# A change to a kernel

A Trainium2 kernel in raw Bass. Each change is traced through the code before it is run; then its result is given, and at the end why.

## The inputs

From the reference program:

~~~python
kernel_name = 'mk_conv_preact_d1_conv_nhwc512_f459be'
_drawn_inputs = setup_inputs
def setup_inputs(seed: int = 0):
    np.random.seed(seed)
    _w = jnp.asarray
    def _rec_inputs():
        import jax
        import jax.numpy as jnp
        _gk = jax.random.key(seed)
        x = -0.000125 + 0.9999 * jax.random.normal(jax.random.fold_in(_gk, 1), (16, 64, 64, 512), jnp.float32)
        return x
    x = _rec_inputs()
    def _L0_conv_setup():
        import jax, jax.numpy as jnp
        import numpy as np
        B, H, W, C = (16, 64, 64, 512)
        C2 = C // 2
        LN_EPS = 0.001
        key = jax.random.key(seed)
        ks = jax.random.split(key, 8)
        s = 0.02
        return {'x': jax.random.normal(ks[0], (B, H, W, C), dtype=jnp.float32), 'ch_wv_w': jax.random.normal(ks[1], (C, C2), dtype=jnp.float32) * s, 'ch_wv_b': jnp.zeros((C2,), jnp.float32), 'ch_wq_w': jax.random.normal(ks[2], (C, 1), dtype=jnp.float32) * s, 'ch_wq_b': jnp.zeros((1,), jnp.float32), 'ch_wz_w': jax.random.normal(ks[3], (C2, C), dtype=jnp.float32) * s, 'ch_wz_b': jnp.zeros((C,), jnp.float32), 'ln_gamma': jnp.ones((C,), jnp.float32), 'ln_beta': jnp.zeros((C,), jnp.float32), 'sp_wv_w': jax.random.normal(ks[4], (C, C2), dtype=jnp.float32) * s, 'sp_wv_b': jnp.zeros((C2,), jnp.float32), 'sp_wq_w': jax.random.normal(ks[5], (C, C2), dtype=jnp.float32) * s, 'sp_wq_b': jnp.zeros((C2,), jnp.float32)}
    _L0_conv_all = _L0_conv_setup()
    _L0_conv_in = {k: v for k, v in _L0_conv_all.items() if k in ('ch_wv_w', 'ch_wv_b', 'ch_wq_w', 'ch_wq_b', 'ch_wz_w', 'ch_wz_b', 'ln_gamma', 'ln_beta', 'sp_wv_w', 'sp_wv_b', 'sp_wq_w', 'sp_wq_b', )}
    del _L0_conv_all
    return {
        "x": x,
        "L0_conv_ch_wv_w": _L0_conv_in["ch_wv_w"],
        "L0_conv_ch_wv_b": _L0_conv_in["ch_wv_b"],
        "L0_conv_ch_wq_w": _L0_conv_in["ch_wq_w"],
        "L0_conv_ch_wq_b": _L0_conv_in["ch_wq_b"],
        "L0_conv_ch_wz_w": _L0_conv_in["ch_wz_w"],
        "L0_conv_ch_wz_b": _L0_conv_in["ch_wz_b"],
        "L0_conv_ln_gamma": _L0_conv_in["ln_gamma"],
        "L0_conv_ln_beta": _L0_conv_in["ln_beta"],
        "L0_conv_sp_wv_w": _L0_conv_in["sp_wv_w"],
        "L0_conv_sp_wv_b": _L0_conv_in["sp_wv_b"],
        "L0_conv_sp_wq_w": _L0_conv_in["sp_wq_w"],
        "L0_conv_sp_wq_b": _L0_conv_in["sp_wq_b"],
    }
def setup_inputs(seed=0):
    import zlib
    import numpy as np
    out = dict(_drawn_inputs(seed))
    spreads = {'L0_conv_ch_wv_b': (0.0, 1.134),
     'L0_conv_ch_wz_b': (0.0, 0.345),
     'L0_conv_ln_gamma': (1.0, 0.6),
     'L0_conv_ln_beta': (0.0, 0.8),
     'L0_conv_sp_wv_b': (0.0, 2.0),
     'L0_conv_sp_wq_b': (0.0, 2.0)}
    factors = {'L0_conv_ch_wv_w': 8.0,
     'L0_conv_ch_wq_w': 8.0,
     'L0_conv_sp_wv_w': 25.089,
     'L0_conv_sp_wq_w': 64.0}
    for name, (base, spread) in spreads.items():
        noise = np.random.default_rng([zlib.crc32(name.encode()), seed]).standard_normal(out[name].shape)
        drawn = base * np.exp(spread * noise) if base else spread * noise
        out[name] = jnp.asarray(drawn.astype(out[name].dtype))
    for name, factor in factors.items():
        out[name] = (out[name] * factor).astype(out[name].dtype)
    return out
~~~

## The kernel

This version passes the check below. Parts that the changes do not touch are left out, as marked.

~~~python
from contextlib import ExitStack
import concourse.bass as bass
from concourse import mybir
F32 = mybir.dt.float32
BF16 = mybir.dt.bfloat16
ALU = mybir.AluOpType
ACT = mybir.ActivationFunctionType
AX = mybir.AxisListType
P = 128
IMAGES, TOKENS, C = 16, 64 * 64, 512
TILES = TOKENS // P
J = C // P
D = C // 2
H = D // P
GROUP = 16
BLOCK = 64
# ... lines 17 to 19 left out
QUADS = TILES // QUAD
CHUNKS = TILES // CHUNK
PART = 16
PARTS = (0, PART, TILES)
SHARED = 6
DVE_DOTS = TILES - SHARED
STRIPS = 4
SW = P // STRIPS
GN_EPS, LN_EPS = 1e-5, 1e-3
EVENTS = (
# ... lines 30 to 38 stand in the diff
class Image:
    def __init__(self, b, slot, use):
        self.b, self.slot, self.use = b, slot, use
    def at(self, count, n):
        return self.b * count + n
def comes(value):
    return not isinstance(value, int) or value > 0
def image(i, off):
    return Image(i * 2 + off, off % 2, i + off // 2)
def build(nc, x, w, out):
    ctx = ExitStack()
    with ctx:
        def sb(name, shape, dt=F32):
            return ctx.enter_context(nc.sbuf_tensor(name, shape, dt))
        def sem(name):
            return ctx.enter_context(nc.semaphore(name))
        xs = sb("xs", [P, 2, TILES, C])
        stage = sb("stage", [P, 2, CHUNK, C])
        shiftb = sb("shiftb", [P, 4, C])
        q_junk = sb("q_junk", [P, 2, C], BF16)
        t_junk = sb("t_junk", [P, 2, C], BF16)
        partial = sb("partial", [P, C])
        diag = sb("diag", [P, J, P])
        u_row = sb("u_row", [P, 2, C])
        w_row = sb("w_row", [P, 2, C])
        wvz = sb("wvz", [P, J, C])
# ... lines 65 to 67 left out
        wv2t = sb("wv2t", [P, H, C])
        ident = sb("ident", [P, P])
        ident_block = sb("ident_block", [P, BLOCK])
        ones = sb("ones", [P, P])
        block16 = sb("block16", [P, P])
        sel = sb("sel", [P, 2])
        wq_col = sb("wq_col", [P, J])
        bv_col = sb("bv_col", [P, H])
# ... lines 76 to 78 left out
        bv2_col = sb("bv2_col", [P, H])
# ... lines 80 to 90 left out
        qdot = sb("qdot", [P, TILES])
        logit = sb("logit", [P, TILES])
# ... lines 93 to 101 left out
        prob = sb("prob", [P, TILES])
# ... lines 103 to 106 left out
        pool_y = sb("pool_y", [P, J])
# ... lines 108 to 118 left out
        zden = sb("zden", [P, J])
        cw = sb("cw", [P, J])
        ucol = sb("ucol", [P, J])
        wcol = sb("wcol", [P, J])
        ycent = sb("ycent", [P, J])
        ymean = sb("ymean", [P, J])
        qrow = sb("qrow", [1, D])
        qmax = sb("qmax", [1, 1])
# ... lines 127 to 136 stand in the diff
        tden = sb("tden", [P, TILES])
        gate = sb("gate", [P, 2, TILES])
        halves = sb("halves", [P, J])
        def bank(name):
            return ctx.enter_context(nc.psum_tensor(name, [P, C], F32))
        gram_ps = bank("gram_ps")
        sum_ps = bank("sum_ps")
        weighted_ps = bank("weighted_ps")
        wq_ps = bank("wq_ps")
        v_ps = bank("v_ps")
        small = bank("small")
        part_ps = (weighted_ps, wq_ps)
        part_sums = (diag[:].rearrange("p j c -> p (j c)"), partial[:])
        w_diag = partial[:].rearrange("p (j c) -> p j c", c=P)
        gain_ps = [bank("gain0"), bank("gain1")]
        ev = {name: sem(name) for name in EVENTS + PART_EVENTS}
# ... lines 153 to 174 left out
        added = sem("added")
# ... lines 176 to 178 left out
        wv_t = stage[:, 0, 0:H, :]
        wz = stage[:, 0, H:2 * H, :]
        block = ctx.enter_context(nc.Block())
        def phases(engine, phase):
# ... lines 183 to 186 left out
            last = IMAGES - 1
            phase(image(last // 2, 0), image(last // 2, 1), None)
        LAST = image((IMAGES - 1) // 2, 1)
        @block.sync
        def _(sp):
            def load(img, q):
                tiles = slice(q * QUAD, (q + 1) * QUAD)
                if not (isinstance(img.b, int) and img.b < 2):
                    sp.wait_ge(scaled, img.at(TILES, QUAD * (q + 1) - 2 * TILES))
                sp.dma_start(xs[:, img.slot, tiles, :],
                             xv[bass.ds(img.b, 1), :, tiles, :].rearrange("o p t c -> (o p) t c")
                             ).then_inc(loaded[img.slot][q], 16)
            def store(img, k):
                sp.wait_ge(added, img.at(TILES, (k + 1) * CHUNK))
                sp.dma_start(ov[bass.ds(img.b, 1), :, k * CHUNK:(k + 1) * CHUNK, :].rearrange("o p t c -> (o p) t c"),
                             stage[:, k % 2, :, :]).then_inc(stored[k % 2], 16)
            def phase(prev, cur, nxt):
                def loads(lo, hi):
                    if nxt:
                        for q in range(lo, hi):
                            load(nxt, q)
                def stores(lo, hi):
# ... lines 209 to 216 stand in the diff
                stores(3, 4)
            for dst, src in ((wq_col, w["ch_wq_w"]), (bv_col, w["ch_wv_b"]), (bz_col, w["ch_wz_b"]),
                             (gamma, w["ln_gamma"]), (beta, w["ln_beta"]), (bv2_col, w["sp_wv_b"]),
                             (bq2_row, w["sp_wq_b"].rearrange("(o d) -> o d", o=1)),
                             (bq, w["ch_wq_b"].rearrange("(o d) -> o d", o=1).to_broadcast([P, 1]))):
                sp.dma_start(dst[:], src).then_inc(vectors_in, 16)
            for q in range(QUADS):
# ... lines 224 to 227 left out
            sp.dma_start(wv2t[:], w["sp_wv_w_t"].rearrange("(h p) c -> p h c", p=P)).then_inc(spatial_in, 16)
            phases(sp, phase)
            for k in range(CHUNKS):
                store(LAST, k)
# ... lines 232 to 234 left out
        def _(pool):
            nc.gpsimd.memset(ident[:], 0.0).then_inc(made, 1)
            nc.gpsimd.memset(ones[:], 1.0).then_inc(made, 1)
            nc.gpsimd.memset(block16[:], 1.0 / GROUP).then_inc(made, 1)
            nc.gpsimd.memset(sel[:, 0:1], 1.0 / (SW * TOKENS)).then_inc(made, 1)
            nc.gpsimd.memset(sel[:, 1:2], 1.0 / SW).then_inc(made, 1)
# ... lines 241 to 243 left out
            nc.gpsimd.affine_select(out=ident[:], in_=ident[:], compare_op=ALU.not_equal, fill=1.0, base=0,
                                    pattern=[[-1, P]], channel_multiplier=1).then_inc(made, 1)
            blocks = block16[:].rearrange("p (g e) -> p g e", e=GROUP)
            nc.gpsimd.affine_select(out=blocks, in_=blocks, compare_op=ALU.is_ge, fill=0.0, base=0,
# ... lines 248 to 250 left out
            nc.gpsimd.affine_select(out=blocks, in_=blocks, compare_op=ALU.is_ge, fill=0.0, base=GROUP - 1,
                                    pattern=[[GROUP, P // GROUP], [0, GROUP]], channel_multiplier=-1
                                    ).then_inc(made, 1)
            def add(img, lo, hi):
                for t in range(lo, hi):
                    pool.wait_ge(scaled, img.at(TILES, t + 1))
                    pool.wait_ge(gain_done, img.at(TILES, t + 1))
                    dst = stage[:, t // CHUNK % 2, t % CHUNK, :]
                    nc.gpsimd.tensor_tensor(dst, dst, shiftb[:, t % 4, :], ALU.add).then_inc(added, 1)
# ... lines 260 to 270 stand in the diff
                nc.gpsimd.tensor_tensor(rs[:, img.slot, :], var[:], halves[:], ALU.pow).then_inc(ev["rs"], 1)
            def layer_power(img):
                pool.wait_ge(ev["z_var"], img.b + 1)
# ... lines 274 to 293 stand in the diff
                for t in range(lo, hi):
                    s = gate[:, img.slot, t:t + 1]
                    if t % CHUNK == 0:
                        act.wait_ge(gate_done, img.at(CHUNKS, t // CHUNK + 1))
                    if comes(img.at(TILES, t - 3)):
                        act.wait_ge(added, img.at(TILES, t - 3))
                    nc.scalar.activation(shiftb[:, t % 4, :], w_row[:, img.slot, :], ACT.Copy, scale=s)
                    if comes(img.at(TILES, t - 1)):
                        act.wait_ge(scaled, img.at(TILES, t - 1))
                    nc.scalar.activation(gain_ps[t % 2][:], u_row[:, img.slot, :], ACT.Identity, scale=s,
                                         bias=1.0).then_inc(gain_done, 1)
# ... lines 305 to 311 stand in the diff
                act.wait_ge(ev["max_neg"], cur.at(2, h + 1))
                c = slice(PARTS[h], PARTS[h + 1])
                nc.scalar.activation(prob[:, c], logit[:, c], ACT.Exp, bias=neg_max[:, h:h + 1],
                                     accum_out=mass[:, h:h + 1]).then_inc(ev["probs"], 1)
            def sums_out(cur, h):
                act.wait_ge(ev["weighted_ps"], cur.at(2, h + 1))
                nc.scalar.activation(part_sums[h], part_ps[h][:], ACT.Copy).then_inc(ev["weighted"], 1)
            def gate_exps(img, k):
                act.wait_ge(t_dotted, img.at(TILES, (k + 1) * CHUNK))
                c = slice(k * CHUNK, (k + 1) * CHUNK)
                nc.scalar.activation(texp[:, c], tdot[:, c], ACT.Exp, scale=-1.0, bias=shift[:]
                                     ).then_inc(gate_exp, 1)
            def stats(img):
# ... lines 325 to 337 stand in the diff
                sums_out(cur, 0)
                probs(cur, 1)
                act.wait_ge(ev["max_lower"], cur.b + 1)
                nc.scalar.activation(factor[:], neg_max[:], ACT.Exp, scale=-1.0, bias=neg_all[:]
# ... lines 342 to 382 stand in the diff
        def _(pe):
            pe.wait_ge(made, CONSTS + 1)
            def gram(img, lo, hi):
                for t in range(lo, hi):
                    if t % QUAD == 0:
                        pe.wait_ge(loaded[img.slot][t // QUAD], img.use * 16 + 16)
                    if t == 0:
# ... lines 390 to 393 left out
                    tile = xs[:, img.slot, t, :]
                    s = (t % STRIPS) * SW
                    nc.tensor.matmul(sum_ps[s:s + SW, :], ones[:, 0:SW], tile, start=t < STRIPS,
                                     stop=t >= TILES - STRIPS)
                    for j in range(J):
                        for e in range(SIDES):
                            cols = tile[:, j * P + e * BLOCK:j * P + (e + 1) * BLOCK]
                            last = nc.tensor.matmul(gram_ps[e * BLOCK:(e + 1) * BLOCK, j * BLOCK:(j + 1) * BLOCK],
                                                    cols, cols, start=t == 0 and j == 0,
                                                    stop=t == TILES - 1 and j == J - 1, skip_group_check=True)
                    if t == TILES - 1:
                        last.then_inc(ev["stat_ps"], 1)
            def row(dst, column_diag):
                return nc.tensor.matmul(dst[:], ones[:], column_diag.rearrange("p j c -> p (j c)"),
                                        start=True, stop=True)
            def pool_part(cur, h):
                pe.wait_ge(ev["weighted"], cur.at(2, h + 1))
                for j in range(J):
                    last = nc.tensor.matmul(part_ps[h][:, j:j + 1], part_sums[h][:, j * P:(j + 1) * P],
                                            sel[:, 1:2], start=True, stop=True)
                last.then_inc(ev["pooled_ps"], 1)
            def stats(img):
                pe.wait_ge(ev["sum_copied"], img.b + 1)
                for j in range(J):
                    last = nc.tensor.matmul(small[:, j:j + 1], partial[:, j * P:(j + 1) * P], sel[:, 0:1],
                                            start=True, stop=True)
                last.then_inc(ev["stat_group_ps"], 1)
                pe.wait_ge(ev["stat_mean"], img.b + 1)
                pe.wait_ge(ev["square_col"], img.b + 1)
                nc.tensor.matmul(small[:, 8:8 + 2 * J], block16[:], stat[:, img.slot, :], start=True,
                                        stop=True).then_inc(ev["stat_group"], 1)
                pe.wait_ge(ev["mwq_col"], img.b + 1)
                nc.tensor.matmul(small[:, 16:17], ones[:], mwq_sum[:], start=True, stop=True)
                pe.wait_ge(ev["wq_diag"], img.b + 1)
                row(wq_ps, diag[:]).then_inc(ev["wq_row"], 1)
            def softmax(cur, h, fill):
# ... lines 430 to 441 stand in the diff
                if h == 1:
                    nc.tensor.matmul(small[:, 62:64], ones[:], mass[:], start=True, stop=True
                                     ).then_inc(ev["mass_ps"], 1)
                lo, hi = PARTS[h], PARTS[h + 1]
                for t in range(lo, hi):
                    s = (t % STRIPS) * SW
                    last = nc.tensor.matmul(part_ps[h][s:s + SW, :], prob[:, t:t + 1].to_broadcast([P, SW]),
                                            xs[:, cur.slot, t, :], start=t < lo + STRIPS, stop=t >= hi - STRIPS)
                last.then_inc(ev["weighted_ps"], 1)
            def columns(dst, weight, rhs, blocks, depth):
                for o in range(blocks):
                    for i in range(depth):
                        last = nc.tensor.matmul(dst[:, o:o + 1], weight[:, i, o * P:(o + 1) * P], rhs[:, i:i + 1],
# ... lines 455 to 469 stand in the diff
                    last = nc.tensor.matmul(small[0:1, D:2 * D], ymean[:, j:j + 1], wq2[:, j, :], start=j == 0,
                                            stop=j == J - 1)
                last.then_inc(ev["q_ps"], 1)
                pe.wait_ge(ev["u_diag"], cur.b + 1)
                row(weighted_ps, diag[:]).then_inc(ev["u_ps"], 1)
                pe.wait_ge(ev["w_diag"], cur.b + 1)
                row(wq_ps, w_diag).then_inc(ev["w_ps"], 1)
                pe.wait_ge(ev["q_inv"], cur.b + 1)
                for h in range(H):
                    last = nc.tensor.matmul(small[:, 40 + h:41 + h], qrow[:, h * P:(h + 1) * P], ainv[:],
# ... lines 480 to 503 stand in the diff
            stats(image(0, 0))
            pe.wait_ge(weights_in, 16 * 2)
            pe.wait_ge(vectors_in, 16 * 8)
            for j in range(J):
                if j >= 2:
                    pe.wait_ge(product, j - 1)
                for h in range(H):
                    last = nc.tensor.matmul(gain_ps[j % 2][:], wv_t[:, h, j * P:(j + 1) * P], wz[:, h, :],
                                            start=h == 0, stop=h == H - 1)
                last.then_inc(product_ps, 1)
            columns(small[:, 52:52 + J], wz, bv_col, J, H).then_inc(bias_ps, 1)
            pe.wait_ge(bias, 2)
            nc.tensor.matmul(small[:, 56:57], ones[:], bvz_sum[:], start=True, stop=True).then_inc(bias_ps, 1)
# ... lines 517 to 519 left out
        def _(dve):
# ... lines 521 to 523 left out
            v.tensor_scalar(bq_part[:], bq[:], 1.0 / P, None, ALU.mult).then_inc(bq_parted, 1)
# ... lines 525 to 528 left out
            def dots(img, lo, hi, row_ps, dst, junk, dotted, count):
                for t in range(lo, hi):
                    if comes(img.at(count, t - 1)):
                        dve.wait_ge(dotted, img.at(count, t - 1))
                    v.tensor_tensor_reduce(out=junk[:, t % 2, :], in0=xs[:, img.slot, t, :], in1=row_ps[:],
                                           scale=1.0, scalar=0.0, op0=ALU.mult, op1=ALU.add,
                                           accum_out=dst[:, t:t + 1]).then_inc(dotted, 1)
            def q_dots(img, lo, hi):
                dots(img, lo, hi, wq_ps, qdot, q_junk, q_dotted, DVE_DOTS)
            def gate_dots(img, lo, hi):
                dots(img, lo, hi, v_ps, tdot, t_junk, t_dotted, TILES)
            def gates(img, k):
                c = slice(k * CHUNK, (k + 1) * CHUNK)
                dve.wait_ge(gate_exp, img.at(CHUNKS, k + 1))
                v.tensor_scalar(tden[:, c], texp[:, c], 1.0, None, ALU.add).then_inc(gate_den, 1)
                dve.wait_ge(gate_den, img.at(CHUNKS, k + 1))
                v.reciprocal(gate[:, img.slot, c], tden[:, c]).then_inc(gate_done, 1)
            def scale(img, lo, hi):
                for t in range(lo, hi):
                    k, r = t // CHUNK, t % CHUNK
                    if r == 0:
                        if comes(img.at(16 * CHUNKS // 2, 16 * (k // 2))):
                            dve.wait_ge(stored[k % 2], img.at(16 * CHUNKS // 2, 16 * (k // 2)))
                    dve.wait_ge(gain_done, img.at(TILES, t + 1))
                    v.tensor_tensor(stage[:, k % 2, r, :], xs[:, img.slot, t, :], gain_ps[t % 2][:],
                                    ALU.mult).then_inc(scaled, 1)
            def part_max(img, h):
                c = slice(PARTS[h], PARTS[h + 1])
                dve.wait_ge(q_dotted, img.at(DVE_DOTS, min(PARTS[h + 1], DVE_DOTS)))
                if h == 1:
                    dve.wait_ge(q_summed, img.at(SHARED, SHARED))
                v.tensor_scalar(logit[:, c], qdot[:, c], small[:, 16:17], None, ALU.add, ALU.max,
                                accum_out=lmax[:, h:h + 1]).then_inc(ev["logits_max"], 1)
                dve.wait_ge(ev["logits_max"], img.at(2, h + 1))
            def whole_max(img, h):
                dve.wait_ge(ev["max_t"], img.at(2, h + 1))
                v.tensor_reduce(one_max[:], small[0:1, P:2 * P], AX.X, ALU.max).then_inc(ev["max_one"], 1)
            def lower_max(img, h):
                dve.wait_ge(ev["max_ps"], img.at(2, h + 1))
                v.tensor_copy(neg_max[:, h:h + 1], small[:, 60:61]).then_inc(ev["max_neg"], 1)
            def diagonal(dst, column, name):
                ins = v.tensor_tensor(dst, ident[:].unsqueeze(1).to_broadcast([P, J, P]),
                                      column.unsqueeze(2).to_broadcast([P, J, P]), ALU.mult)
                ins.then_inc(ev[name], 1)
            def stats(img, cur):
                def fill(dot, tile):
                    if cur:
                        gate_dots(cur, dot[0], dot[1])
                        scale(cur, tile[0], tile[1])
                dve.wait_ge(ev["stat_ps"], img.b + 1)
                for j in range(J):
                    last = v.tensor_tensor_reduce(out=diag[:, j, 0:BLOCK],
                                                  in0=gram_ps[:, j * BLOCK:(j + 1) * BLOCK], in1=ident_block[:],
                                                  scale=1.0 / TOKENS, scalar=0.0, op0=ALU.mult, op1=ALU.add,
# ... lines 583 to 592 stand in the diff
                dve.wait_ge(ev["stat_group_sb"], img.b + 1)
                v.tensor_tensor(m2[:], g[:, 0:J], g[:, 0:J], ALU.mult).then_inc(ev["stat_m2"], 1)
                dve.wait_ge(ev["stat_m2"], img.b + 1)
# ... lines 596 to 602 stand in the diff
                diagonal(diag[:], wqs[:], "wq_diag")
# ... lines 604 to 610 stand in the diff
                        scale(prev, lo, hi)
                def dots_prev(lo, hi):
                    if prev:
# ... lines 614 to 627 stand in the diff
                whole_max(cur, 0)
                q_dots(cur, PART + 2, PART + 4)
# ... lines 630 to 663 stand in the diff
                                       in1=pool_a[:], op0=ALU.mult, op1=ALU.add).then_inc(ev["pooled_n"], 1)
# ... lines 665 to 692 stand in the diff
                v.reciprocal(cw[:], zden[:]).then_inc(ev["cw"], 1)
                dve.wait_ge(ev["cw"], cur.b + 1)
                v.tensor_tensor(ucol[:], cw[:], r, ALU.mult).then_inc(ev["u"], 1)
                dve.wait_ge(ev["u"], cur.b + 1)
                v.tensor_tensor(ymean[:], ycent[:], ucol[:], ALU.mult).then_inc(ev["y_mean"], 1)
# ... lines 698 to 749 stand in the diff
                v.tensor_reduce(wvz_sum[:, j:j + 1], gain_ps[j % 2][:], AX.X, ALU.add).then_inc(product_sum, 1)
                dve.wait_ge(product_sum, j + 1)
                v.tensor_scalar(wvz_mean[:, j:j + 1], wvz_sum[:, j:j + 1], 1.0 / C, None, ALU.mult
                                ).then_inc(product_mean, 1)
                dve.wait_ge(product_mean, j + 1)
                v.tensor_scalar(wvz[:, j, :], gain_ps[j % 2][:], wvz_mean[:, j:j + 1], None, ALU.subtract
                                ).then_inc(product, 1)
            dve.wait_ge(bias_ps, 1)
            v.tensor_tensor(bvz[:], small[:, 52:52 + J], bz_col[:], ALU.add).then_inc(bias, 1)
            dve.wait_ge(bias, 1)
            v.tensor_reduce(bvz_sum[:], bvz[:], AX.X, ALU.add).then_inc(bias, 1)
            dve.wait_ge(bias_ps, 2)
            v.tensor_scalar(bvz_mean[:], small[:, 56:57], 1.0 / C, None, ALU.mult).then_inc(bias, 1)
            dve.wait_ge(bias, 3)
# ... lines 764 to 774 stand in the diff
    import numpy as np
    import concourse.bacc as bacc
    from concourse.bass_utils import run_bass_kernel_spmd as run
    nc = bacc.Bacc("TRN2", target_bir_lowering=False, num_devices=1)
    arrays = {"x": np.ascontiguousarray(inputs["x"])}
    for name in ("ch_wv_b", "ch_wq_w", "ch_wq_b", "ch_wz_w", "ch_wz_b", "ln_gamma", "ln_beta",
                 "sp_wv_b", "sp_wq_w", "sp_wq_b"):
# ... lines 782 to 791 left out
~~~

## The check

Each version is built for the chip and then run in the instruction-level simulator with its race detector on. The run must end, and the outputs must be finite and agree with the reference within bounds. A version can fail by a data race, a semaphore race, a deadlock, NaN or inf, wrong values, a read of memory that it has not written, or a refusal by the build. The simulator fills memory that was never written with NaN and refuses most reads of bytes that still belong to an earlier tile. The race detector takes semaphore waits and drains, with what follows from them, as order. Queue order serves between TensorE's matmuls and transposes, except in the row-tile case below; on another engine it does not order a compute instruction's write after an earlier compute instruction's read, whatever the distance. It also counts as data races, when nothing orders them, two engines on one PSUM bank and 32-partition quadrant, reads included; two matmuls from different row tiles of one tiling mode into one bank and quadrant; and two Pool instructions in which different Q7 cores both read or both write the same 16 partitions, the cores being counted from each operand's start partition. A wait on an engine's compute instruction covers its earlier compute instructions. Most reads of SBUF or PSUM bytes last written under another tensor's name are refused, padding included.

## Change 1, to the kernel above

~~~diff
--- before.py
+++ after.py
@@ -30,9 +30,9 @@
     "sum_copied", "square_col", "stat_ps", "stat_mean", "stat_group_ps", "stat_group", "stat_group_sb", "stat_m2",
     "stat_var", "rs", "wq_col", "mwq_col", "wq_diag", "wq_row", "wq_copied",
     "max_lower", "factor", "mass_ps", "mass_sum", "mass_inv", "part_weight", "pooled_a", "pooled_n", "pooled",
-    "z_ps", "z", "z_sq", "z_var_ps", "z_var", "z_rstd", "z_gamma", "z_beta", "z_exp", "z_den", "cw", "u", "w",
-    "y_cent", "y_mean", "q_ps", "q_row", "q_max", "q_exp", "q_inv", "a_ps", "a", "k_ps", "v_col",
-    "shift_a", "shift_b", "shift_ps", "shift", "v_diag", "v_row", "u_diag", "u_ps", "u_row", "w_diag", "w_ps",
+    "z_row_ps", "z_row", "z_ps", "z", "z_sq", "z_var_ps", "z_var", "z_rstd", "z_gamma", "z_beta", "z_exp", "z_den", "cw", "u", "w",
+    "y_cent", "y_mean", "q_ps", "q_row", "q_max", "q_exp", "q_inv", "a_ps", "a", "k_ps", "a_bias",
+    "shift", "v_row", "u_diag", "u_ps", "u_row", "w_diag", "w_ps",
     "w_row",
 )
 PART_EVENTS = ("logits_max", "max_t", "max_one", "max_ps", "max_neg", "probs", "weighted_ps", "weighted", "pooled_ps")
@@ -127,10 +127,7 @@
         asum = sb("asum", [1, 1])
         ainv = sb("ainv", [1, 1])
         acol = sb("acol", [P, H])
-        kcol = sb("kcol", [P, J])
-        terms = sb("terms", [P, J])
-        vm = sb("vm", [P, 1])
-        vm_ab = sb("vm_ab", [P, 1])
+        a_bias = sb("a_bias", [P, 1])
         shift = sb("shift", [P, 1])
         tdot = sb("tdot", [P, TILES])
         texp = sb("texp", [P, TILES])
@@ -209,8 +206,10 @@
                     if prev:
                         for k in range(lo, hi):
                             store(prev, k)
-                loads(0, 4)
-                stores(0, 2)
+                loads(0, 3)
+                stores(0, 1)
+                loads(3, 4)
+                stores(1, 2)
                 loads(4, 6)
                 stores(2, 3)
                 loads(6, 8)
@@ -260,11 +259,11 @@
             def products(img, prev):
                 pool.wait_ge(ev["wq_copied"], img.b + 1)
                 if prev:
-                    pool.wait_ge(added, prev.at(TILES, 16))
+                    pool.wait_ge(added, prev.at(TILES, 14))
                 for n in range(SHARED):
                     if comes(img.at(SHARED, n - 1)):
                         pool.wait_ge(q_summed, img.at(SHARED, n - 1))
-                    nc.gpsimd.tensor_tensor(shiftb[:, 2 + n % 2, :], xs[:, img.slot, DVE_DOTS + n, :], partial[:],
+                    nc.gpsimd.tensor_tensor(shiftb[:, n % 2, :], xs[:, img.slot, DVE_DOTS + n, :], partial[:],
                                             ALU.mult).then_inc(q_product, 1)
             def group_power(img):
                 pool.wait_ge(ev["stat_var"], img.b + 1)
@@ -274,20 +273,20 @@
                 nc.gpsimd.tensor_tensor(zrstd[:], zvar[:], halves[:, 0:1], ALU.pow).then_inc(ev["z_rstd"], 1)
             def phase(prev, cur, nxt):
                 if prev:
-                    add(prev, 8, 16)
+                    add(prev, 7, 14)
                 products(cur, prev)
                 if prev:
-                    add(prev, 16, 23)
+                    add(prev, 14, 18)
                 layer_power(cur)
                 if prev:
-                    add(prev, 23, 32)
-                add(cur, 0, 5)
+                    add(prev, 18, 32)
+                add(cur, 0, 2)
                 if nxt:
                     group_power(nxt)
-                add(cur, 5, 8)
+                add(cur, 2, 7)
             group_power(image(0, 0))
             phases(pool, phase)
-            add(LAST, 8, 32)
+            add(LAST, 7, 32)
         @block.scalar
         def _(act):
             def gains(img, lo, hi):
@@ -305,7 +304,7 @@
             def product_sums(img, lo, hi):
                 for n in range(lo, hi):
                     act.wait_ge(q_product, img.at(SHARED, n + 1))
-                    part = shiftb[:, 2 + n % 2, :]
+                    part = shiftb[:, n % 2, :]
                     nc.scalar.activation(part, part, ACT.Copy, accum_out=qdot[:, DVE_DOTS + n:DVE_DOTS + n + 1]
                                          ).then_inc(q_summed, 1)
             def probs(cur, h):
@@ -325,13 +324,10 @@
                 act.wait_ge(ev["stat_ps"], img.b + 1)
                 nc.scalar.activation(partial[:], sum_ps[:], ACT.Copy).then_inc(ev["sum_copied"], 1)
             def phase(prev, cur, nxt):
-                if prev:
-                    gate_exps(prev, 2)
-                    gains(prev, 8, 9)
                 act.wait_ge(ev["wq_row"], cur.b + 1)
                 nc.scalar.activation(partial[:], wq_ps[:], ACT.Copy).then_inc(ev["wq_copied"], 1)
                 if prev:
-                    gains(prev, 9, 18)
+                    gains(prev, 8, 16)
                 product_sums(cur, 0, 3)
                 probs(cur, 0)
                 product_sums(cur, 3, SHARED)
@@ -342,41 +338,42 @@
                                      ).then_inc(ev["factor"], 1)
                 if prev:
                     act.wait_ge(q_summed, cur.at(SHARED, SHARED))
-                    gains(prev, 18, 20)
+                    gate_exps(prev, 2)
                 sums_out(cur, 1)
                 if prev:
-                    gains(prev, 20, 24)
-                    gate_exps(prev, 3)
-                    gains(prev, 24, 26)
+                    gains(prev, 16, 18)
+                act.wait_ge(ev["z_row_ps"], cur.b + 1)
+                nc.scalar.activation(partial[:], weighted_ps[:], ACT.Copy).then_inc(ev["z_row"], 1)
+                if prev:
+                    gains(prev, 18, 21)
                 act.wait_ge(ev["z_beta"], cur.b + 1)
                 nc.scalar.activation(zexp[:], zbet[:], ACT.Exp, scale=-1.0).then_inc(ev["z_exp"], 1)
                 if prev:
-                    gains(prev, 26, 28)
+                    gains(prev, 21, 23)
                 act.wait_ge(ev["q_max"], cur.b + 1)
                 nc.scalar.activation(qrow[:], qrow[:], ACT.Exp, bias=qmax[:], accum_out=asum[:]
                                      ).then_inc(ev["q_exp"], 1)
-                if prev:
-                    gains(prev, 28, 29)
                 act.wait_ge(ev["u_ps"], cur.b + 1)
                 nc.scalar.activation(u_row[:, cur.slot, :], weighted_ps[:], ACT.Copy).then_inc(ev["u_row"], 1)
-                if prev:
-                    gains(prev, 29, 30)
                 act.wait_ge(ev["w_ps"], cur.b + 1)
                 nc.scalar.activation(w_row[:, cur.slot, :], wq_ps[:], ACT.Copy).then_inc(ev["w_row"], 1)
                 if prev:
-                    gains(prev, 30, 32)
+                    gains(prev, 23, 24)
+                    gate_exps(prev, 3)
+                    gains(prev, 24, 32)
                 act.wait_ge(ev["shift"], cur.b + 1)
                 gate_exps(cur, 0)
-                gains(cur, 0, 2)
-                gate_exps(cur, 1)
-                gains(cur, 2, 5)
+                gains(cur, 0, 3)
                 if nxt:
                     stats(nxt)
-                gains(cur, 5, 8)
+                gains(cur, 3, 6)
+                gate_exps(cur, 1)
+                gains(cur, 6, 8)
             stats(image(0, 0))
             phases(act, phase)
+            gains(LAST, 8, 12)
             gate_exps(LAST, 2)
-            gains(LAST, 8, 15)
+            gains(LAST, 12, 15)
             gate_exps(LAST, 3)
             gains(LAST, 15, 32)
         @block.tensor
@@ -430,12 +427,12 @@
                 pe.wait_ge(ev["logits_max"], cur.at(2, h + 1))
                 nc.tensor.transpose(small[0:1, P:2 * P], lmax[:, h:h + 1], ident[:]).then_inc(ev["max_t"], 1)
                 if h == 0:
-                    fill(11, 12)
+                    fill(8, 9)
                 pe.wait_ge(ev["max_one"], cur.at(2, h + 1))
                 nc.tensor.matmul(small[:, 60:61], neg_row[:], one_max[:], start=True, stop=True
                                  ).then_inc(ev["max_ps"], 1)
                 if h == 0:
-                    fill(12, 13)
+                    fill(9, 10)
                 else:
                     pool_part(cur, 0)
                 pe.wait_ge(ev["probs"], cur.at(2, h + 1))
@@ -455,15 +452,24 @@
                                                 start=i == 0, stop=i == depth - 1)
                 return last
             def channel(cur, fill):
-                fill(14, 15)
+                fill(10, 11)
                 pool_part(cur, 1)
-                fill(15, 16)
                 pe.wait_ge(ev["pooled"], cur.b + 1)
-                columns(small[:, 28:28 + J], wvz, pool_y, J, J).then_inc(ev["z_ps"], 1)
+                for i in range(J):
+                    last = nc.tensor.matmul(weighted_ps[i * SW:(i + 1) * SW, :],
+                                            pool_y[:, i:i + 1].to_broadcast([P, SW]), wvz[:, i, :],
+                                            start=True, stop=True)
+                last.then_inc(ev["z_row_ps"], 1)
+                fill(11, 12)
+                pe.wait_ge(ev["z_row"], cur.b + 1)
+                for j in range(J):
+                    last = nc.tensor.matmul(small[:, 28 + j:29 + j], partial[:, j * P:(j + 1) * P], sel[:, 1:2],
+                                            start=True, stop=True)
+                last.then_inc(ev["z_ps"], 1)
                 pe.wait_ge(ev["z_sq"], cur.b + 1)
                 nc.tensor.matmul(small[:, 36:37], ones[:], zsq[:], start=True, stop=True
                                  ).then_inc(ev["z_var_ps"], 1)
-                fill(16, 17)
+                fill(12, 14)
             def spatial(cur, fill):
                 pe.wait_ge(ev["y_mean"], cur.b + 1)
                 for j in range(J):
@@ -480,24 +486,23 @@
                                             start=True, stop=True)
                 last.then_inc(ev["a_ps"], 1)
                 pe.wait_ge(ev["a"], cur.b + 1)
-                columns(small[:, 44:44 + J], wv2t, acol, J, H).then_inc(ev["k_ps"], 1)
-                fill(17, 18)
-                pe.wait_ge(ev["v_diag"], cur.b + 1)
-                row(v_ps, diag[:]).then_inc(ev["v_row"], 1)
-                pe.wait_ge(ev["shift_b"], cur.b + 1)
-                nc.tensor.matmul(small[:, 48:49], ones[:], vm_ab[:], start=True, stop=True
-                                 ).then_inc(ev["shift_ps"], 1)
+                for h in range(H):
+                    nc.tensor.matmul(v_ps[:], acol[:, h:h + 1].to_broadcast([P, P]), wv2t[:, h, :], start=h == 0,
+                                     stop=h == H - 1)
+                for h in range(H):
+                    last = nc.tensor.matmul(small[:, 48:49], acol[:, h:h + 1].to_broadcast([P, P]),
+                                            bv2_col[:, h:h + 1], start=h == 0, stop=h == H - 1)
+                last.then_inc(ev["k_ps"], 1)
             def phase(prev, cur, nxt):
                 def fill(lo, hi):
                     if nxt:
                         gram(nxt, lo, hi)
-                fill(0, 11)
+                fill(0, 8)
                 softmax(cur, 0, fill)
-                fill(13, 14)
                 softmax(cur, 1, fill)
                 channel(cur, fill)
                 spatial(cur, fill)
-                fill(18, TILES)
+                fill(14, TILES)
                 if nxt:
                     stats(nxt)
             gram(image(0, 0), 0, TILES)
@@ -583,10 +588,10 @@
                                                   accum_out=stat[:, img.slot, J + j:J + j + 1])
                 last.then_inc(ev["square_col"], 1)
                 dve.wait_ge(ev["square_col"], img.b + 1)
-                fill((19, 20), (4, 5))
+                fill((13, 14), (2, 2))
                 dve.wait_ge(ev["stat_group_ps"], img.b + 1)
                 v.tensor_copy(stat[:, img.slot, 0:J], small[:, 0:J]).then_inc(ev["stat_mean"], 1)
-                fill((20, 21), (5, 5))
+                fill((14, 14), (2, 3))
                 dve.wait_ge(ev["stat_group"], img.b + 1)
                 g = gstat[:, img.slot, :]
                 v.tensor_copy(g, small[:, 8:8 + 2 * J]).then_inc(ev["stat_group_sb"], 1)
@@ -596,7 +601,7 @@
                 v.scalar_tensor_tensor(out=var[:], in0=g[:, J:2 * J], scalar=GN_EPS, in1=m2[:], op0=ALU.add,
                                             op1=ALU.subtract).then_inc(ev["stat_var"], 1)
                 dve.wait_ge(ev["stat_var"], img.b + 1)
-                fill((21, 22), (5, 6))
+                fill((14, 15), (3, 4))
                 dve.wait_ge(ev["rs"], img.b + 1)
                 v.tensor_tensor(wqs[:], wq_col[:], rs[:, img.slot, :], ALU.mult).then_inc(ev["wq_col"], 1)
                 dve.wait_ge(ev["wq_col"], img.b + 1)
@@ -604,7 +609,7 @@
                 v.tensor_tensor_reduce(out=mwq[:], in0=g[:, 0:J], in1=wqs[:], scale=-1.0, scalar=bq_part[:],
                                        op0=ALU.mult, op1=ALU.add, accum_out=mwq_sum[:]
                                        ).then_inc(ev["mwq_col"], 1)
-                fill((22, 24), (6, 8))
+                fill((15, 16), (4, 7))
             def phase(prev, cur, nxt):
                 def fill_prev(lo, hi):
                     if prev:
@@ -614,14 +619,13 @@
                         gate_dots(prev, lo, hi)
                 m = gstat[:, cur.slot, 0:J]
                 r = rs[:, cur.slot, :]
-                fill_prev(8, 9)
                 dve.wait_ge(ev["wq_copied"], cur.b + 1)
                 q_dots(cur, 0, 1)
                 if prev:
-                    gates(prev, 2)
-                for n in range(1, 8):
-                    q_dots(cur, n, n + 1)
-                    fill_prev(8 + n, 9 + n)
+                    gates(prev, 1)
+                for n in range(7):
+                    fill_prev(7 + n, 8 + n)
+                    q_dots(cur, 1 + n, 2 + n)
                 q_dots(cur, 8, PART)
                 part_max(cur, 0)
                 q_dots(cur, PART, PART + 2)
@@ -630,34 +634,37 @@
                 lower_max(cur, 0)
                 q_dots(cur, PART + 4, DVE_DOTS)
                 part_max(cur, 1)
-                dots_prev(24, 25)
+                dots_prev(16, 17)
                 whole_max(cur, 1)
-                dots_prev(25, 26)
+                dots_prev(17, 18)
                 lower_max(cur, 1)
-                fill_prev(16, 17)
+                dots_prev(18, 19)
                 dve.wait_ge(ev["max_neg"], cur.at(2, 2))
                 v.tensor_tensor(neg_all[:], neg_max[:, 0:1], neg_max[:, 1:2], ALU.min
                                 ).then_inc(ev["max_lower"], 1)
-                dots_prev(26, 27)
-                fill_prev(17, 18)
+                fill_prev(14, 15)
+                dots_prev(19, 20)
                 dve.wait_ge(ev["factor"], cur.b + 1)
                 dve.wait_ge(ev["mass_ps"], cur.b + 1)
                 v.tensor_tensor_reduce(out=mass_junk[:], in0=small[:, 62:64], in1=factor[:], scale=1.0, scalar=0.0,
                                        op0=ALU.mult, op1=ALU.add, accum_out=mass_sum[:]
                                        ).then_inc(ev["mass_sum"], 1)
-                dots_prev(27, 28)
+                dots_prev(20, 21)
                 dve.wait_ge(ev["mass_sum"], cur.b + 1)
                 v.reciprocal(inv_mass[:], mass_sum[:]).then_inc(ev["mass_inv"], 1)
-                fill_prev(18, 19)
+                dots_prev(21, 22)
                 dve.wait_ge(ev["mass_inv"], cur.b + 1)
                 v.tensor_scalar(part_weight[:], factor[:], inv_mass[:], None, ALU.mult
                                 ).then_inc(ev["part_weight"], 1)
-                dots_prev(28, 29)
+                dots_prev(22, 24)
                 dve.wait_ge(ev["part_weight"], cur.b + 1)
                 dve.wait_ge(ev["pooled_ps"], cur.at(2, 1))
                 v.scalar_tensor_tensor(out=pool_a[:], in0=part_ps[0][:, 0:J], scalar=part_weight[:, 0:1], in1=m,
                                        op0=ALU.mult, op1=ALU.subtract).then_inc(ev["pooled_a"], 1)
-                fill_prev(19, 20)
+                fill_prev(15, 16)
+                dots_prev(24, 25)
+                if prev:
+                    gates(prev, 2)
                 dve.wait_ge(ev["pooled_ps"], cur.at(2, 2))
                 dve.wait_ge(ev["pooled_a"], cur.b + 1)
                 v.scalar_tensor_tensor(out=pool_n[:], in0=part_ps[1][:, 0:J], scalar=part_weight[:, 1:2],
@@ -665,28 +672,25 @@
                 dve.wait_ge(ev["pooled_n"], cur.b + 1)
                 v.tensor_tensor(pool_y[:], pool_n[:], r, ALU.mult).then_inc(ev["pooled"], 1)
                 v.tensor_tensor(ycent[:], stat[:, cur.slot, 0:J], m, ALU.subtract).then_inc(ev["y_cent"], 1)
-                dots_prev(29, 30)
-                fill_prev(20, 21)
-                dots_prev(30, 31)
-                fill_prev(21, 22)
-                dots_prev(31, 32)
-                fill_prev(22, 23)
+                dots_prev(25, 26)
+                fill_prev(16, 17)
+                dots_prev(26, 27)
+                fill_prev(17, 18)
                 dve.wait_ge(ev["z_ps"], cur.b + 1)
                 v.tensor_tensor(zcent[:], small[:, 28:28 + J], bvz[:], ALU.add).then_inc(ev["z"], 1)
                 dve.wait_ge(ev["z"], cur.b + 1)
                 v.tensor_tensor_reduce(out=zjunk[:], in0=zcent[:], in1=zcent[:], scale=1.0 / C, scalar=0.0,
                                        op0=ALU.mult, op1=ALU.add, accum_out=zsq[:]).then_inc(ev["z_sq"], 1)
                 v.tensor_tensor(zgam[:], zcent[:], gamma[:], ALU.mult).then_inc(ev["z_gamma"], 1)
-                if prev:
-                    gates(prev, 3)
+                dots_prev(27, 28)
                 dve.wait_ge(ev["z_var_ps"], cur.b + 1)
                 v.tensor_scalar(zvar[:], small[:, 36:37], LN_EPS, None, ALU.add).then_inc(ev["z_var"], 1)
-                fill_prev(23, 24)
+                fill_prev(18, 19)
                 dve.wait_ge(ev["z_gamma"], cur.b + 1)
                 dve.wait_ge(ev["z_rstd"], cur.b + 1)
                 v.scalar_tensor_tensor(out=zbet[:], in0=zgam[:], scalar=zrstd[:], in1=beta[:], op0=ALU.mult,
                                        op1=ALU.add).then_inc(ev["z_beta"], 1)
-                fill_prev(24, 25)
+                dots_prev(28, 29)
                 dve.wait_ge(ev["z_exp"], cur.b + 1)
                 v.tensor_scalar(zden[:], zexp[:], 1.0, None, ALU.add).then_inc(ev["z_den"], 1)
                 dve.wait_ge(ev["z_den"], cur.b + 1)
@@ -698,52 +702,50 @@
                 diagonal(diag[:], ucol[:], "u_diag")
                 v.scalar_tensor_tensor(out=wcol[:], in0=ucol[:], scalar=-1.0, in1=m, op0=ALU.mult,
                                        op1=ALU.mult).then_inc(ev["w"], 1)
-                fill_prev(25, 26)
+                fill_prev(19, 20)
                 dve.wait_ge(ev["w"], cur.b + 1)
                 diagonal(w_diag, wcol[:], "w_diag")
+                dots_prev(29, 30)
+                fill_prev(20, 21)
                 dve.wait_ge(ev["q_ps"], cur.b + 1)
                 v.tensor_tensor(qrow[:], small[0:1, D:2 * D], bq2_row[:], ALU.add).then_inc(ev["q_row"], 1)
                 dve.wait_ge(ev["q_row"], cur.b + 1)
                 v.tensor_reduce(qmax[:], qrow[:], AX.X, ALU.max, negate=True).then_inc(ev["q_max"], 1)
-                fill_prev(26, 27)
+                dots_prev(30, 32)
                 dve.wait_ge(ev["q_exp"], cur.b + 1)
                 v.reciprocal(ainv[:], asum[:]).then_inc(ev["q_inv"], 1)
-                fill_prev(27, 28)
+                fill_prev(21, 22)
                 dve.wait_ge(ev["a_ps"], cur.b + 1)
                 v.tensor_copy(acol[:], small[:, 40:40 + H]).then_inc(ev["a"], 1)
                 dve.wait_ge(ev["a"], cur.b + 1)
-                fill_prev(28, 30)
+                fill_prev(22, 24)
+                if prev:
+                    gates(prev, 3)
                 dve.wait_ge(ev["k_ps"], cur.b + 1)
-                v.tensor_tensor(kcol[:], small[:, 44:44 + J], ucol[:], ALU.mult).then_inc(ev["v_col"], 1)
-                dve.wait_ge(ev["v_col"], cur.b + 1)
-                dve.wait_ge(ev["u_ps"], cur.b + 1)
-                diagonal(diag[:], kcol[:], "v_diag")
-                v.tensor_tensor_reduce(out=terms[:], in0=kcol[:], in1=m, scale=1.0, scalar=0.0, op0=ALU.mult,
-                                       op1=ALU.add, accum_out=vm[:]).then_inc(ev["shift_a"], 1)
-                dve.wait_ge(ev["shift_a"], cur.b + 1)
-                v.tensor_tensor_reduce(out=terms[:, 0:H], in0=acol[:], in1=bv2_col[:], scale=-1.0, scalar=vm[:],
-                                       op0=ALU.mult, op1=ALU.add, accum_out=vm_ab[:]
-                                       ).then_inc(ev["shift_b"], 1)
-                fill_prev(30, 32)
+                v.tensor_scalar(a_bias[:], small[:, 48:49], -1.0, None, ALU.mult).then_inc(ev["a_bias"], 1)
+                fill_prev(24, 25)
+                dve.wait_ge(ev["a_bias"], cur.b + 1)
+                dve.wait_ge(ev["w_row"], cur.b + 1)
+                v.tensor_tensor_reduce(out=q_junk[:, 0, :], in0=v_ps[:], in1=w_row[:, cur.slot, :], scale=-1.0,
+                                       scalar=a_bias[:], op0=ALU.mult, op1=ALU.add, accum_out=shift[:]
+                                       ).then_inc(ev["shift"], 1)
+                dve.wait_ge(ev["u_row"], cur.b + 1)
+                v.tensor_tensor(v_ps[:], v_ps[:], u_row[:, cur.slot, :], ALU.mult).then_inc(ev["v_row"], 1)
+                fill_prev(25, 26)
                 dve.wait_ge(ev["v_row"], cur.b + 1)
-                gate_dots(cur, 0, 4)
-                dve.wait_ge(ev["shift_ps"], cur.b + 1)
-                v.tensor_copy(shift[:], small[:, 48:49]).then_inc(ev["shift"], 1)
-                gate_dots(cur, 4, 12)
+                for n in range(6):
+                    gate_dots(cur, n, 1 + n)
+                    fill_prev(26 + n, 27 + n)
+                gate_dots(cur, 6, 12)
                 gates(cur, 0)
-                gate_dots(cur, 12, 16)
                 scale(cur, 0, 1)
-                gate_dots(cur, 16, 17)
+                gate_dots(cur, 12, 13)
                 scale(cur, 1, 2)
-                gates(cur, 1)
-                for n in range(2):
-                    gate_dots(cur, 17 + n, 18 + n)
-                    scale(cur, 2 + n, 3 + n)
                 if nxt:
                     stats(nxt, cur)
                 else:
-                    gate_dots(cur, 19, 24)
-                    scale(cur, 4, 8)
+                    gate_dots(cur, 13, 16)
+                    scale(cur, 2, 7)
             stats(image(0, 0), None)
             for j in range(J):
                 dve.wait_ge(product_ps, j + 1)
@@ -764,11 +766,14 @@
             v.tensor_scalar(bvz[:], bvz[:], bvz_mean[:], None, ALU.subtract).then_inc(bias, 1)
             dve.wait_ge(bias, 4)
             phases(dve, phase)
-            gate_dots(LAST, 24, 28)
+            gates(LAST, 1)
+            gate_dots(LAST, 16, 20)
+            scale(LAST, 7, 9)
+            gate_dots(LAST, 20, 24)
+            scale(LAST, 9, 12)
             gates(LAST, 2)
-            scale(LAST, 8, 10)
-            gate_dots(LAST, 28, 32)
-            scale(LAST, 10, 14)
+            gate_dots(LAST, 24, 32)
+            scale(LAST, 12, 14)
             gates(LAST, 3)
             scale(LAST, 14, 32)
 def kernel(**inputs):
~~~

### Trace

1. Hunks in order.
 - EVENTS: adds `z_row_ps`, `z_row`, `a_bias`; drops `v_col`, `shift_a`, `shift_b`, `shift_ps`, `v_diag`.
 - Tensors: drops `kcol`, `terms`, `vm`, `vm_ab`; adds `a_bias` [P,1].
 - SP: loads and stores regrouped.
 - Pool: products go to `shiftb[:, n % 2]` behind `added` 14; add ranges move.
 - ACT: product_sums slots move; gains and gate_exps regrouped; new copy `weighted_ps` to `partial`.
 - PE: gram fills move; z through four column tiles in `weighted_ps`; v by broadcast `acol` into `v_ps`.
 - DVE: shift from `v_ps` and `w_row`; in-place `v_ps` times `u_row`; dots, scales and gates regrouped; tail.

2. Ranges must tile 0..32.
 - Pool add: cur 0-2, 2-7; prev 7-14, 14-18, 18-32; LAST 7-32.
 - ACT gains: cur 0-3, 3-6, 6-8; prev 8-16, 16-18, 18-21, 21-23, 23-24, 24-32; LAST 8-12, 12-15, 15-32. gate_exps: 0, 1 in cur; 2, 3 in prev.
 - DVE scale cur: 0, 1, then stats (2,2), (2,3), (3,4), (4,7). Prev: 7..13 in the loop, 14, 15, 16, 17, 18, 19, 20, 21, 22-24, 24, 25, 26..31. The last phase scales 2-7.
 - DVE gate_dots cur: 0..5, 6-12, 12, then 13, none, 14, 15 to 16. Prev: 16 to 32 without a gap. gates: 0 in cur; 1, 2, 3 in prev.
 - PE fill: 0-8, 8, 9, 10, 11, 12-14, 14-32. All complete.

3. CHUNK must be found. The add covers `t // CHUNK % 2`, gate_exps run 0..3, and `stored` counts `16 * CHUNKS // 2`; so CHUNK = 8 and CHUNKS = 4. `gate_exps(cur, 1)` waits for `t_dotted` 16, reached in DVE stats at dot 15. The gate for chunk 1 is made by `gates(prev, 1)` in the next phase.

4. Could the gates deadlock? ACT order in cur: gate_exp 0, gains 0-3, stats(nxt), gains 3-6, gate_exp 1, gains 6-8. Gains t needs `scaled` t-1 and `added` t-3. DVE before stats scales 0 and 1; gain 2 needs scaled 1. Gain 3 needs scaled 2, and gain 5 needs scaled 4. DVE `stats` waits `stat_ps`, sums squares, then waits `stat_group_ps`, which needs ACT's `sum_copied`. ACT reaches stats(nxt) after gain 2, which needs scaled 1: done earlier. DVE scale 2 uses gain 2, already issued. Scale 3, in fill (14,15),(3,4), needs gain 3, which needs scaled 2 and `added` 0; it issues. DVE then waits `rs`: Pool does add(cur, 0, 2), needing scaled 2 and gain 2, then group_power(nxt); fine. Scale 4-7 needs gains 4, 5, 6. Gain 6 sits after gate_exp 1, which needs dots to 16: dots 15 comes before scale 4-7 in the same fill. Gain 6 needs scaled 5 and added 3: Pool add(cur, 2, 7) follows. Gain 7 needs scaled 6 and added 4; good.

5. Next phase start: ACT waits `wq_row`, copies `wq_ps`, then gains(prev, 8, 16). DVE waits `wq_copied`, does q_dots 0, gates(prev, 1), scale 7 with gain 7. Gain 8 waits gate_done 2, given. Scale 8..13 run beside gains 8..14. Gain 14 needs scaled 13, gain 15 needs scaled 14. ACT is stuck at gain 15 until scale 14, since gains 8-16 means through 15: `scaled` at t-1 = 14 is a count, meaning tiles 0..13 are done. So gain 15 needs scale 13, not 14, and `added` 12. DVE scales 13 in the loop. Pool add(prev, 7, 14), then products. Gain 15's added 12 is met.

6. Store back-pressure: scale 8 needs no stored condition at k=1 beyond the earlier image; scale 16 needs stored[0] for chunk 0, from `added` 8. SP order: loads(0,3), stores(0,1), loads(3,4), stores(1,2). Loads of nxt wait `scaled` of prev's image, QUAD * (q+1). Eight loads and QUADS = 8 give QUAD = 4. loads(0,3) need scaled(prev) 12; store 0 needs added 8; load 3 needs scaled 16; store 1 needs added 16; loads 4-6 need scaled 24. DVE scale 16 needs store 0, which needs load 2, scaled 12: met. Scale 24 needs store 1 with load 3: met. The LAST phase has prev but no nxt, which is looser.

7. PE gram against these loads: fill(0,8) before softmax needs quads 0-1, scaled 8; scale 7 is in the DVE loop, needing no PE event except `wq_row`, through ACT's `wq_copied`. fill(8,9) lies after `max_t` of softmax 0 and needs quad 2, scaled 12: in the loop. fill(11,12) uses quad 2. fill(12,14) needs quad 3, scaled 16 = tile 15, scaled before `pooled`. It follows `z_var_ps`; fine. fill(14,32) needs all scales, ending in DVE's fill_prev(31), which comes after `k_ps`; PE has already given it.

8. DVE against ACT mid-phase. fill_prev(14) precedes the `factor` wait; gain 14 comes before product_sums on ACT. Scale 15 uses gain 15. gate_exps(prev, 2) needs `t_dotted` 24 after `factor`: DVE dots 22-24 precede the `pooled_ps` wait for part 0, which needs sums_out(0), earlier. gates(prev, 2) waits it and it comes. sums_out(1) needs weighted_ps h=1, needing only probs. Gains 16, 17 need gate_done 3 and scaled 16, added 14. Scale 16, 17 sit after `pooled`. ACT then waits `z_row_ps`, from PE after `pooled`. Gain 17 needs scaled 16 only. Pool add 14..18 after products is free; products wait `added` 14, its own. Gain 18-20 need scaled 19 and added 17; gain 20 needs scale 18, which waits `z_var_ps`, given. But DVE's z_beta needs Pool's `z_rstd`: Pool add(prev, 14, 18) needs scale 17, done before `z_ps`. Good. Gain 20's need of `added` 17 is met.

9. Then z_exp; DVE scale 19, 20 by gains up to 20. Gains 21, 22 need scaled 21 (tile 20): before `q_ps`. q_exp, u_ps, w_ps copies follow. DVE `fill_prev(22, 24)` needs gain 23, in gains(prev, 23, 24) after `w_row`. `w_ps` is issued before `q_inv`; fine. gate_exp 3 needs dots 32: done before q_exp. gates 3 gives gains 24 onward. Scale 24 before `shift` uses gain 24. ACT gains 24-32 precede `shift`; DVE scales 25..31 interleave dots, after issuing `shift`. No cycle.

10. Who else uses the shift slots? Products write `shiftb[:, 0..1]`; gains write `shiftb[:, t % 4]` with t up to 15 before product_sums. Gain t waits `added` t-3, and gains 14 and 15 touch slots 2 and 3. Slots 0, 1 were last used by t = 12, 13; Pool waits `added` 14. The next users are gains 16, 17, after ACT waits `q_summed` 6. Closed; this explains the move.

11. Are the column tiles in `weighted_ps` a bank clash? Output partitions `i*SW` with K = 128 and M = 32 are column tiles, quadrants 0..3; the same row tile (all 128 rows). This equals the form of `sum_ps` and the weighted matmul. Each `start` clears its own quadrant. Prior readers: pool_a reads `part_ps[0]` before `pooled`. The next writer of the bank, row u, follows DVE `u_diag`, after `z_exp`, after ACT's copy. ACT `partial` prior readers: PE pool_part(1), observed via `pooled_n`, hence `pooled`. Later writer `w_diag` on DVE follows `z_exp`, past `z_ps`. `sel[:, 1:2]` is 1/SW: 32 equal rows per quadrant sum to the four-term sum. Correct.

12. v: `acol` broadcast gives k over C on all partitions, written to `v_ps`. Its old readers are prev's gate dots, finished by 32 before `q_exp` on DVE, and `a` follows on the same queue; does PE's wait on `a` cover them? A wait on an engine's compute instruction covers its earlier compute instructions. `small[:, 48:49]` broadcasts acol·bv2. K = 128, M = 128; both fp32. wv2t is [P,H,C], N = 512: one bank. `spatial_in` wait stands in lines left out or earlier; `phases` follows it for the passing code, though `bv2_col` was read by DVE before and now PE; PE waits `vectors_in` 128 in the printed head.

13. Values: old shift was sum(k·u·m) - a·b; new is -1·(sum k·w) + a_bias with w = -u·m, so sum k·u·m - ab. Is `scalar` the initial value of accumulate, as in `mwq`? Yes, same form. Rows w_row and u_row are all-partition copies of C. v = k·u in order. In-place `v_ps` write reads one PSUM input and one SBUF; the shift instruction likewise. The in-place write follows the shift's read of `v_ps` on DVE. A write after an earlier read needs order on DVE: between them stands only `dve.wait_ge(ev["u_row"], ...)`, an ACT semaphore, not `shift`. Is that closed otherwise? `u_row` is incremented by ACT before `w_row`, independent of the shift read. The write covers bytes of `v_ps` that the shift instruction reads, and the check says queue order does not order a write after an earlier read on engines other than TensorE, whatever the distance. No drain is printed between.

14. Does the passing code show the same shape unguarded? `q_junk` is guarded by `q_dotted` t-1, `stat_mean` copies by events, and the `wvz_sum` and `wvz` reads of `gain_ps` are never overwritten on DVE. `diag` writes cross through PE waits. `zgam` writes nothing the square reads. So no printed DVE overwrite of read bytes lacks a wait. Similarly `q_junk[:, 0]` is rewritten after q dots whose `q_dotted` was waited at part_max; fine. `shift` against ACT's earlier gate_exps(prev, 3): gates(prev, 3) waited it.

15. The new in-place product on `v_ps` against the shift dot's read is the one unordered pair, met on every image. The other rearrangements close: no slot cycle, values match. The forecast is a report of a data race on `v_ps`.

Verdict before the run: it fails with a data race (chance of passing: 19 in 100).

### Result

The version passed the check.

## Why change 1 passed

A near version deadlocked:

~~~text
DeadlockException: Deadlock detected!
simulate(): machine quiescent with 48 timeline(s) still parked — deadlock:
  core 0 I-1202: parked on SemWait { wait: SyncWait { sync_type: semaphore, id: 204, ant_name: Some("scaled"), wait_mode: sem_ge_reg, wait_value: None, wait_reg: Some("Activation_tmp_1199") }, receive_overhead_ns: 8 }
  core 0 I-2849: parked on SemWait { wait: SyncWait { sync_type: semaphore, id: 145, ant_name: Some("q_inv"), wait_mode: sem_ge_reg, wait_value: None, wait_reg: Some("PE_tmp_2633") }, receive_overhead_ns: 29 }
[cut]
~~~

From that version to this one:

~~~diff
--- before.py
+++ after.py
@@ -350,5 +350,5 @@
                 nc.scalar.activation(zexp[:], zbet[:], ACT.Exp, scale=-1.0).then_inc(ev["z_exp"], 1)
                 if prev:
-                    gains(prev, 21, 24)
+                    gains(prev, 21, 23)
                 act.wait_ge(ev["q_max"], cur.b + 1)
                 nc.scalar.activation(qrow[:], qrow[:], ACT.Exp, bias=qmax[:], accum_out=asum[:]
@@ -359,4 +359,5 @@
                 nc.scalar.activation(w_row[:, cur.slot, :], wq_ps[:], ACT.Copy).then_inc(ev["w_row"], 1)
                 if prev:
+                    gains(prev, 23, 24)
                     gate_exps(prev, 3)
                     gains(prev, 24, 32)
~~~

The two versions differ only in the ACT/DVE exchange around `q_exp`. The rule, from the code: `gains` waits `scaled` at `t - 1` before gain t. Gain 22 therefore needs `scaled` 21, tiles 0 to 20, and `fill_prev(20, 21)` stands before DVE's `q_ps` wait. So `gains(prev, 21, 23)` can finish before ACT runs `q_exp`.

Gain 23 needs tile 21. DVE scales it in `fill_prev(21, 22)`, after `dve.wait_ge(ev["q_exp"], ...)` and after issuing `q_inv`. The passing version issues gain 23 only after the `w_row` copy, whose `w_ps` PE produces before waiting `q_inv`. DVE's `fill_prev(22, 24)` then gets its gain.

The near version had `gains(prev, 21, 24)` before `q_exp`. ACT waited there for tile 21, DVE waited for `q_exp`, and PE waited for `q_inv`. The message shows the `scaled` wait (register `Activation_tmp_1199`) and the `q_inv` wait (`PE_tmp_2633`). That these two are gain 23 and `spatial` is likely; the DVE wait is not in the uncut part.

The shift read and the in-place `v_ps` product have no printed completion wait between them. The detector reported no race, contrary to the order rule as stated; the run does not say why.

The trace in hindsight. Step 13 produced the wrong forecast. It took `v.tensor_tensor(v_ps[:], v_ps[:], u_row[:, cur.slot, :], ALU.mult)` after the shift reduction as a race that the detector would report, from the stated rule on queue order. It was right that `u_row` does not cover the read, but the run reported nothing. Step 15 was right that the pair is met on every image, but its forecast of a report was false. Step 14 supported it only with a survey of other lines, which proves no report. What could be seen beforehand is that both instructions walk the same `v_ps` elements in the same order, the second one in place; the run does not show that this is why no report came, and a simulator pass settles nothing for the chip.

Step 9 did reach the place where the near version hung: gain 22 needs tile 20, before `q_ps`. It did not note that moving gain 23 ahead of `q_exp` would close the cycle. Step 12 answered its question on `a` rightly: `a` follows the old gate dots on DVE, and a wait on an engine's compute instruction covers its earlier compute instructions.

To carry over. When work is interleaved between two in-order engines, convert each count wait to its tile number and check that this tile is issued before the other engine waits, directly or through a third engine, for anything that the first one issues after that count wait.
